# A change to a kernel

A Trainium2 kernel in raw Bass. Each change is traced through the code before it is run; then its result is given, and at the end why.

## The inputs

The reference program's inputs, by name, type and shape:

~~~text
x: float32 [1250, 1024]
src: int32 [20000]
dst: int32 [20000]
edge_weight: float32 [20000]
L0_gnn_wenc: float32 [500, 1024]
L0_gnn_benc: float32 [500]
L0_gnn_wdec: float32 [1024, 500]
L0_gnn_bdec: float32 [1024]
L0_gnn_conv_weight: float32 [500, 500]
L0_gnn_lin_weight: float32 [500, 500]
L0_ffn_rhs: float32 [1024, 1024]
L1_gnn_W1: float32 [1024, 512]
L1_gnn_b1: float32 [512]
L1_gnn_Wg: float32 [4, 1024, 1]
L1_gnn_bg: float32 [4, 1]
L1_ffn_W_r: float32 [1024, 1024]
L1_ffn_W_k: float32 [1024, 1024]
L1_ffn_W_v: float32 [1024, 1024]
L1_ffn_mu_r: float32 [1024]
L1_ffn_mu_k: float32 [1024]
~~~

## The kernel

This version passes the check below. Parts that the changes do not touch are left out, as marked.

~~~python
from contextlib import ExitStack
import concourse.bass as bass
from concourse import mybir
F32 = mybir.dt.float32
BF16 = mybir.dt.bfloat16
I32 = mybir.dt.int32
ALU = mybir.AluOpType
ACT = mybir.ActivationFunctionType
AX = mybir.AxisListType
N, D, E = 1250, 1024, 20000
TN = 125
NT = N // TN
CH = E // TN
EMB = 500
MB = EMB // TN
KD = D // 128
H = 512
STEPS = 4
W = 25
NWIN = N // W
PADN = N + W
HALF = 512
# ... lines 23 to 32 stand in the diff
        def sem(name):
            return ctx.enter_context(nc.semaphore(name))
        def sb(name, shape, dt=F32):
            return ctx.enter_context(nc.sbuf_tensor(name, shape, dt))
        arena = sb("arena", [128, ARENA])
        def at(off, n, rows=TN):
            return arena[0:rows, off:off + n]
        def tiles(off, a, b, rows=TN):
            return at(off, a * b, rows).rearrange("p (a b) -> p a b", b=b)
        edges = tiles(0, 2 * NT, PADN)
        counts = edges[:, NT:2 * NT, :]
        X = tiles(0, NT, D)
        o_tail = NT * D
        raw2 = [at(o_tail + b * D, D, 128) for b in range(2)]
        xT = tiles(o_tail, KD, TN, 128)
        o_a = 2 * NT * PADN
        xlnT = tiles(o_a, KD, N, 128)
        h2 = tiles(o_a, NT, EMB)
# ... lines 51 to 56 left out
        wenc = tiles(o_c, KD, EMB, 128)
# ... lines 58 to 61 left out
        o_d = o_c + KD * H
        hT = tiles(o_d, MB, N)
        qR = at(o_d, KD * D // 2, 128).bitcast(BF16).rearrange("p (k n) -> p k n", k=KD)
        o_e = o_d + NT * H
        xin = [at(o_e + b * D, D) for b in range(2)]
        y = [at(o_e + (2 + b) * D, D) for b in range(2)]
        convw = tiles(o_e, MB, EMB)
        linw = tiles(o_e + 2 * D, MB, EMB)
        raw1 = [at(o_e + b * D, D, 128) for b in range(2)]
        qtile = at(o_e, D // 2).bitcast(BF16)
        b1_row = at(o_e, H)
        tmp = [at(o_e + D + b * H, H) for b in range(2)]
        o_f = o_e + 4 * D
        bdec_row = at(o_f, D)
# ... lines 76 to 82 stand in the diff
        e_f = columns(2, 2).rearrange("p (a c) -> p a c", a=2)
        e_w = columns(4)
        w_part = columns(5, 3).rearrange("p (a c) -> p a c", a=3)
        src_lo, s0, s1, s2, key0, key = (columns(8 + i) for i in range(6))
# ... lines 87 to 94 stand in the diff
        o_l = o_tail + 2 * D
        wr = tiles(o_l, KD, D, 128)
        wv = tiles(o_l + KD * D, KD, D, 128)
        o_m = o_l + 2 * KD * D
        xl = tiles(o_m, KD, PN + 1, 128)
        xkT = tiles(o_m + 2008, KD, PN, 128)
        xrT = tiles(o_m + 4008, KD, PN, 128)
        kact = tiles(o_m + 6008, KD, PN, 128)
        gate = [at(o_m + 8008 + b * D, D) for b in range(2)]
        yl = [at(o_m + 10056 + b * D, D) for b in range(2)]
        mixt = [at(o_m + 12104 + b * PN, PN, 128) for b in range(2)]
        last_col = at(o_m + 12604, KD, 128)
        prod = tmp
        assert o_m + 12612 <= wk_off[2] and wk_off[4] + D <= o_e + D and o_f + 3 * D <= ARENA
        ident = sb("ident", [128, 128])
        identb = sb("identb", [128, 128], BF16)
        ones = sb("ones", [128, 128])
        iota = sb("iota", [128, NT * W], BF16)
# ... lines 113 to 119 left out
        npass_i = sb("npass_i", [128, 1], I32)
        benc_c = sb("benc_c", [128, MB])
        deg_c = sb("deg_c", [128, NT])
        dis_c = sb("dis_c", [128, NT])
# ... lines 124 to 130 left out
        bg_row = sb("bg_row", [128, STEPS])
        mu = sb("mu", [128, 4, KD])
        ps = ctx.enter_context(nc.psum_tensor("ps", [128, 8, HALF], F32))
        def bank(i, n=HALF, rows=TN, o=0):
# ... lines 135 to 149 stand in the diff
        hot_ready, chunk_sum, chunk_added, edges_done = (sem("hot_ready"), sem("chunk_sum"), sem("chunk_added"),
                                                         sem("edges_done"))
        deg_sum, deg_col, deg_root, dis_set = sem("deg_sum"), sem("deg_col"), sem("deg_root"), sem("dis_set")
        dis_diag, dis_row, norm_set = sem("dis_diag"), sem("dis_row"), sem("norm_set")
        mm, mm_out = sem("mm"), sem("mm_out")
        dec_mm, dec_out, xb_ready = sem("dec_mm"), sem("dec_out"), sem("xb_ready")
        rabs, rmax, rmax_all, rscale, rmul, rround, rq = (sem("rabs"), sem("rmax"), sem("rmax_all"), sem("rscale"), sem("rmul"),
                                                    sem("rround"), sem("rq"))
        q_step, q_turned, q_copied = sem("q_step"), sem("q_turned"), sem("q_copied")
        int_mm, int_scaled, x2_ready = sem("int_mm"), sem("int_scaled"), sem("x2_ready")
        g0_mm, g0_out, g0_added, dots = sem("g0_mm"), sem("g0_out"), sem("g0_added"), sem("dots")
        bias_set, diag_set, a_row, tanh_out = sem("bias_set"), sem("diag_set"), sem("a_row"), sem("tanh_out")
        m_set, slot_free, g_mm, g_out, x3_ready = (sem("m_set"), sem("slot_free"), sem("g_mm"), sem("g_out"),
                                                   sem("x3_ready"))
        mu_set, part_mix, mix_k, mix_r = sem("mu_set"), sem("part_mix"), sem("mix_k"), sem("mix_r")
        last_kept, pair_turned, pair_copied, col_set = (sem("last_kept"), sem("pair_turned"), sem("pair_copied"),
                                                        sem("col_set"))
        k_mm, k_relu, k_sq = sem("k_mm"), sem("k_relu"), sem("k_sq")
        r_mm, r_out, v_mm, v_prod, y_out = sem("r_mm"), sem("r_out"), sem("v_mm"), sem("v_prod"), sem("y_out")
        stored = sem("stored")
        x_t = x.rearrange("(t p) d -> p t d", p=TN)
# ... lines 171 to 173 left out
        NM = STEPS * len(GROUPS) * NT
        block = ctx.enter_context(nc.Block())
        @block.sync
        def _(sp):
# ... lines 178 to 196 stand in the diff
            sp.wait_ge(mm, 12 + NT)
            with sp.Fori(0, KD - 1, 2) as k:
                for b in range(2):
# ... lines 200 to 208 stand in the diff
                    sp.dma_start(raw2[b], tile_of(rhs_t, k + b)).then_inc(ld_raw2[b], 16)
            sp.wait_ge(dec_mm, 2 * NT)
            sp.dma_start(w1, W1.rearrange("(k p) m -> p k m", p=128)).then_inc(ld_w1, 16)
            sp.wait_ge(q_turned, NT)
            sp.dma_start(b1_row, b1.partition_broadcast(TN)).then_inc(ld_b1, 16)
            sp.wait_ge(xb_ready, NT)
# ... lines 215 to 227 left out
            with sp.Fori(0, NT) as t:
                sp.wait_ge(y_out, 2 * t + 2)
                sp.dma_start(tile_of(out_t, t), tile_of(X, t)).then_inc(stored, 16)
            sp.wait_ge(stored, 16 * NT)
        @block.gpsimd
        def _(pool):
            pool.memset(eps[:], EPS).then_inc(consts, 1)
            pool.memset(ones[:], 1.0).then_inc(consts, 1)
            pool.memset(ident[:], 0.0).then_inc(consts, 1)
            pool.memset(identb[:], 0.0).then_inc(consts, 1)
            pool.wait_ge(consts, 4)
            for m in (ident, identb):
                pool.affine_select(out=m[:], in_=m[:], compare_op=ALU.not_equal, fill=1.0, base=0,
                                   pattern=[[-1, 128]], channel_multiplier=1).then_inc(consts, 1)
            pool.iota(iota[:], [[1, NT * W]], base=0, channel_multiplier=0,
# ... lines 243 to 266 stand in the diff
                pool.tensor_tensor(xt, xt, tile_of(gA, t), ALU.add).then_inc(g0_added, 1)
            with pool.Fori(0, NT) as t:
                pool.wait_ge(g_out, (STEPS - 1) * NT + t + 1)
                xt = X[:, bass.ds(t, 1), H:D].rearrange("p a d -> p (a d)")
                pool.tensor_tensor(xt, xt, tile_of(gA, t), ALU.add).then_inc(x3_ready, 1)
            with pool.Fori(0, PAIRS) as c:
                for d in range(KD):
                    pool.wait_ge(k_relu, c * KD + d + 1)
                    pool.tensor_tensor(kact[:, d, :], kact[:, d, :], kact[:, d, :], ALU.mult).then_inc(k_sq, 1)
        @block.vector
        def _(dve):
            def stats(xt, n):
                dve.bn_stats(st[0:TN, 0:6], xt[:, 0:HALF]).then_inc(ln_step, 1)
                dve.bn_stats(st[0:TN, 6:12], xt[:, HALF:D]).then_inc(ln_step, 1)
                dve.wait_ge(ln_step, n * 3 + 2)
                dve.bn_aggr(mv[0:TN, :], st[0:TN, :]).then_inc(ln_var, 1)
                dve.wait_ge(ln_std, n + 1)
                dve.reciprocal(rstd[0:TN, :], std[0:TN, :]).then_inc(ln_step, 1)
                dve.wait_ge(ln_step, n * 3 + 3)
            def normalise(dst_ap, xt):
# ... lines 287 to 299 stand in the diff
                ins.then_inc(prep, 1)
                dve.wait_ge(prep, count[0])
            dve.wait_ge(ld_edges, 48)
            then(dve.tensor_copy(e_f, e_int))
            then(dve.tensor_copy(extremes[:, 0, :], e_f[:, 1, :]))
            then(dve.tensor_scalar(extremes[:, 1, :], e_f[:, 1, :], -1.0, None, ALU.mult))
            then(dve.tensor_scalar(s0, e_f[:, 0, :], 1.0 / TN, 0.5 / TN - 0.5, ALU.mult, ALU.add))
            then(dve.tensor_scalar(s1, s0, MAGIC, None, ALU.add))
            then(dve.tensor_scalar(s2, s1, -MAGIC, None, ALU.add))
            then(dve.scalar_tensor_tensor(src_lo, s2, -float(TN), e_f[:, 0, :], ALU.mult, ALU.add))
# ... lines 310 to 322 stand in the diff
            then(dve.tensor_scalar(flag[0:TN, 1:2], flag[0:TN, 0:1], W - 0.5, None, ALU.is_lt))
            then(dve.tensor_scalar(flag[0:TN, 2:3], flag[0:TN, 1:2], -float(NWIN - 1), float(NWIN),
                                   ALU.mult, ALU.add))
            dve.tensor_copy(npass_i[0:TN, :], flag[0:TN, 2:3]).then_inc(npass_set, 1)
            then(dve.tensor_scalar(s1, reduced[:, 1, :], -1.0, flag[0:TN, 1:2], ALU.mult, ALU.mult))
            then(dve.tensor_scalar(flag[0:TN, 3:4], flag[0:TN, 1:2], -1.0, 1.0, ALU.mult, ALU.add))
# ... lines 329 to 348 stand in the diff
                    in_pass[0] += 1
                    ins.then_inc(window_set, 1)
                    dve.wait_ge(window_set, j * 9 + in_pass[0])
                step(dve.tensor_scalar(flag[0:TN, 0:1], win_start[0:TN, bass.ds(j, 1)], flag[0:TN, 3:4], None,
                                       ALU.mult))
                step(dve.tensor_scalar(s2, s1, flag[0:TN, 0:1], None, ALU.add))
                step(dve.tensor_copy(base_i, s2))
                step(dve.tensor_tensor(s0, e_f[:, 1, :], s2, ALU.subtract))
                step(dve.tensor_scalar(s2, s0, -0.5, None, ALU.is_gt))
                step(dve.scalar_tensor_tensor(s2, s0, W - 0.5, s2, ALU.is_lt, ALU.mult))
# ... lines 359 to 386 stand in the diff
                with dve.Fori(0, NT) as s:
                    part = counts[:, bass.ds(s, 1), t0 * TN:(t0 + k) * TN].rearrange("p a n -> p (a n)")
                    dve.scalar_tensor_tensor(part, part, dis_c[0:TN, bass.ds(s, 1)], bank(5 + g, k * TN),
                                             ALU.mult, ALU.mult).then_inc(norm_set, 1)
            for k in range(KD):
                dve.wait_ge(rabs, k + 1)
                if k == 0:
                    dve.tensor_copy(rs_row, raw1[0]).then_inc(rmax, 1)
                else:
                    dve.wait_ge(rmax, k)
                    dve.tensor_tensor(rs_row, raw1[k % 2], rs_row, ALU.max).then_inc(rmax, 1)
            dve.wait_ge(rmax_all, 1)
            dve.tensor_scalar(rs_row, inv_row, 1e-12, 1.0 / 127.0, ALU.max, ALU.mult).then_inc(rscale, 1)
            dve.wait_ge(rscale, 1)
            dve.reciprocal(inv_row, rs_row).then_inc(rscale, 1)
            def round_rhs(k):
                dve.wait_ge(rmul, k + 1)
# ... lines 404 to 411 stand in the diff
                for h in range(2):
                    dve.wait_ge(dec_mm, 2 * t + h + 1)
                    xh = xt[:, h * HALF:(h + 1) * HALF]
                    dve.tensor_tensor(xh, bank(2 * (t % 2) + h), xh, ALU.add).then_inc(dec_out, 1)
                dve.wait_ge(dec_out, 2 * t + 2)
                stats(xt, t + NT)
                dve.wait_ge(q_step, 6 * t)
                normalise(y[0], xt)
                dve.wait_ge(ln_out, t + NT + 1)
                dve.tensor_reduce(amax[0:TN, :], y[0], AX.X, ALU.max,
                                  apply_absolute_value=True).then_inc(q_step, 1)
                dve.wait_ge(q_step, 6 * t + 1)
                dve.tensor_scalar(qscale[0:TN, :], amax[0:TN, :], 1e-12, 1.0 / 127.0, ALU.max, ALU.mult).then_inc(q_step, 1)
                dve.wait_ge(q_step, 6 * t + 2)
                dve.reciprocal(linv[0:TN, :], qscale[0:TN, :]).then_inc(q_step, 1)
                dve.tensor_copy(lscale[0:TN, t:t + 1], qscale[0:TN, :]).then_inc(q_step, 1)
                dve.wait_ge(q_step, 6 * t + 4)
                dve.tensor_scalar(y[0], y[0], linv[0:TN, :], MAGIC, ALU.mult, ALU.add).then_inc(q_step, 1)
# ... lines 430 to 435 stand in the diff
                                             ALU.mult, ALU.add, dot[0:TN, t:t + 1]).then_inc(dots, 1)
            def integer_tile(t):
                if t > 2:
                    dve.wait_ge(dots, 2 * t - 4)
                for h in range(2):
# ... lines 441 to 443 left out
                    dve.scalar_tensor_tensor(tmp[h], bank(h), lscale[0:TN, t:t + 1],
                                             rs_row[0:TN, h * HALF:(h + 1) * HALF], ALU.mult,
                                             ALU.mult).then_inc(int_scaled, 1)
                    dve.wait_ge(int_scaled, 2 * t + h + 1)
                    xh = X[:, t, h * HALF:(h + 1) * HALF]
                    dve.tensor_tensor(xh, xh, tmp[h], ALU.add).then_inc(x2_ready, 1)
                dve.wait_ge(x2_ready, 2 * t + 2)
                stats(X[:, t, :], t + 2 * NT)
                dve.wait_ge(turned, 2 * NT + 2 * t)
                normalise(y[1], X[:, t, :])
            def graph_input(t):
                dve.wait_ge(g0_mm, t + 1)
                dve.tensor_tensor(gA[:, t, :], bank(4), b1_row, ALU.add).then_inc(g0_out, 1)
# ... lines 457 to 471 left out
            for k in range(STEPS):
                g_in, g_next = (gA, gB) if k % 2 == 0 else (gB, gA)
                def matrix_parts(g):
                    t0, cnt = GROUPS[g]
# ... lines 476 to 480 left out
                def new_state(g):
                    t0, cnt = GROUPS[g]
# ... lines 483 to 512 left out
            def pair_norm(c):
                for b in range(2):
                    xt = X[:, 2 * c + b, :]
# ... lines 516 to 518 left out
            def pair_mix(c):
                for i, (mixed, ready) in enumerate(((xkT, mix_k), (xrT, mix_r))):
# ... lines 521 to 524 left out
                    for k in range(KD):
                        dve.wait_ge(part_mix, 2 * KD * c + i * KD + k + 1)
                        dve.scalar_tensor_tensor(mixed[:, k, :], xl[:, k, 1:PN + 1], mu[:, i, k:k + 1],
                                                 mixt[k % 2], ALU.mult, ALU.add).then_inc(ready, 1)
            def pair_out(c):
                for b in range(2):
                    for h in range(2):
# ... lines 532 to 535 left out
                        dve.tensor_tensor(prod[h], bank(6 + h), gate[b][:, h * HALF:(h + 1) * HALF],
                                          ALU.mult).then_inc(v_prod, 1)
                        dve.wait_ge(v_prod, n + 1)
                        xh = X[:, 2 * c + b, h * HALF:(h + 1) * HALF]
                        dve.tensor_tensor(xh, xh, prod[h], ALU.add).then_inc(y_out, 1)
# ... lines 541 to 547 left out
        @block.scalar
        def _(act):
            def root(n):
# ... lines 551 to 579 stand in the diff
                        act.wait_ge(ld_raw1[k % 2], 16 * (k // 2 + 1))
                        act.activation(raw1[k % 2], raw1[k % 2], ACT.Abs).then_inc(rabs, 1)
                for c0, cn in COLS:
                    act.wait_ge(mm, n + 1)
                    act.activation(houtT[:, m, c0:c0 + cn], bank(n % 4, cn), ACT.Copy).then_inc(mm_out, 1)
                    n += 1
            def q_copy(t):
                act.wait_ge(q_turned, t + 1)
                turned_q = ps[:, 4, :].bitcast(BF16)[:, 0:KD * 126].rearrange("p (k n) -> p k n", k=KD)
                act.activation(qT[:, bass.ds(t, 1), :, :].rearrange("p t k n -> p (t k) n"),
                               turned_q[:, :, 0:TN], ACT.Copy).then_inc(q_copied, 1)
            root(NT)
            with act.Fori(0, NT - 1) as t:
                root(t + NT + 1)
                q_copy(t)
            q_copy(NT - 1)
            def x_copy(t):
                for half in range(2):
                    act.wait_ge(g0_mm, t)
                    act.wait_ge(turned, 2 * NT + 2 * t + half + 1)
                    act.activation(xT[:, 4 * half:4 * half + 4, :],
                                   bank(2 + half, 4 * TN, 128).rearrange("p (k n) -> p k n", k=4),
                                   ACT.Copy).then_inc(turned_out, 1)
# ... lines 603 to 608 left out
            with act.Fori(0, STEPS) as k:
                act.wait_ge(bias_set, k + 1)
                act.wait_ge(a_row, k + 1)
                for g, (t0, cnt) in enumerate(GROUPS):
                    with act.Fori(0, NT) as s:
# ... lines 614 to 618 left out
                        act.activation(m, bank(5 + g, cnt * TN), ACT.Tanh,
                                       bias=bias_b[0:TN, bass.ds(s, 1)]).then_inc(tanh_out, 1)
# ... lines 621 to 629 left out
            def mix_terms(c):
                act.wait_ge(pair_copied, 4 * c + 4)
                act.wait_ge(col_set, c + 1)
                for i, ready in enumerate((mix_k, mix_r)):
                    for k in range(KD):
# ... lines 635 to 640 left out
                        act.activation(mixt[k % 2], xl[:, k, 0:PN], ACT.Copy,
                                       scale=mu[:, 2 + i, k:k + 1]).then_inc(part_mix, 1)
                act.wait_ge(mix_r, KD * c + KD)
                act.activation(last_col, xl[:, :, PN], ACT.Copy).then_inc(last_kept, 1)
            def pair_out(c):
# ... lines 646 to 650 left out
                for b in range(2):
                    for h in range(2):
                        act.wait_ge(r_mm, 4 * c + 2 * b + h + 1)
                        act.activation(gate[b][:, h * HALF:(h + 1) * HALF], bank(4 + h),
                                       ACT.Sigmoid).then_inc(r_out, 1)
# ... lines 656 to 668 left out
        def _(pe):
            def turn(tile, banks, done):
                for half in range(2):
                    for k in range(4):
                        f = 4 * half + k
                        t = pe.transpose(bank(banks[half], TN, 128, k * TN), tile[:, f * 128:(f + 1) * 128],
# ... lines 675 to 742 stand in the diff
                    pe.wait_ge(q_copied, t)
                for f in range(KD):
                    last = pe.transpose(ps[:, 4, :].bitcast(BF16)[:, f * 126:f * 126 + TN],
                                        qtile[:, f * 128:(f + 1) * 128], identb[0:TN, 0:TN])
                last.then_inc(q_turned, 1)
            pe.wait_ge(ld_dec, 16)
            pe.wait_ge(mm_out, NG)
            for t in range(NT):
                for h in range(2):
                    if t >= 2:
                        pe.wait_ge(dec_out, 2 * (t - 2) + h + 1)
                    for k in range(MB):
                        last = pe.matmul(bank(2 * (t % 2) + h), houtT[:, k, t * TN:(t + 1) * TN],
                                         wdec[:, k, h * HALF:(h + 1) * HALF], start=(k == 0), stop=(k == MB - 1))
                    last.then_inc(dec_mm, 1)
# ... lines 758 to 760 left out
            def integer_product(t):
                pe.wait_ge(q_copied, t + 1)
                pe.wait_ge(int_scaled, 2 * t)
                for h in range(2):
                    for k in range(KD):
                        lhs = qT[:, bass.ds(t, 1), k, :].rearrange("p t n -> p (t n)")
                        last = pe.matmul(bank(h), lhs, qR[:, k, h * HALF:(h + 1) * HALF],
                                         start=(k == 0), stop=(k == KD - 1))
                    last.then_inc(int_mm, 1)
            def graph_input(t):
                pe.wait_ge(turned_out, 2 * NT + 2 * t + 2)
                pe.wait_ge(g0_out, t)
                for k in range(KD):
                    last = pe.matmul(bank(4), xT[:, k, :], w1[:, k, :], start=(k == 0), stop=(k == KD - 1))
# ... lines 775 to 793 left out
            with pe.Fori(0, STEPS, 2) as k2:
                for i in range(2):
# ... lines 796 to 799 left out
                    for t in range(NT):
                        last = pe.matmul(bank(5 + t // 4, TN, TN, (t % 4) * TN), ones[0:TN, 0:TN], diag[:, t, :],
                                         start=True, stop=True, skip_group_check=True)
                    last.then_inc(a_row, 1)
                    for g, (t0, cnt) in enumerate(GROUPS):
                        for s in range(NT):
                            pe.wait_ge(m_set, k * (len(GROUPS) * NT) + g * NT + s + 1)
                            for d in range(cnt):
# ... lines 808 to 810 left out
                                last = pe.matmul(bank(t % 5), mring[:, s, d * TN:(d + 1) * TN], g_in[:, s, :],
# ... lines 812 to 819 left out
            def pair_products(c, more):
                pe.wait_ge(pair_copied, 4 * c + 4)
                for d in range(KD):
                    if d >= 4:
                        pe.wait_ge(k_relu, KD * c + d - 3)
                    for k in range(KD):
                        if d == 0:
                            pe.wait_ge(mix_k, KD * c + k + 1)
                        last = pe.matmul(bank(d % 4, PN, 128), wk[k][:, d * 128:(d + 1) * 128], xkT[:, k, :],
                                         start=(k == 0), stop=(k == KD - 1))
                    last.then_inc(k_mm, 1)
                for b in range(2):
                    for h in range(2):
                        pe.wait_ge(r_out, 4 * c + max(2 * b + h - 1, 0))
                        for k in range(KD):
                            if b == 0 and h == 0:
                                pe.wait_ge(mix_r, KD * c + k + 1)
                            last = pe.matmul(bank(4 + h), xrT[:, k, b * TN:(b + 1) * TN],
# ... lines 838 to 842 left out
                for b in range(2):
                    for h in range(2):
                        pe.wait_ge(v_prod, 4 * c + max(2 * b + h - 1, 0))
                        for d in range(KD):
                            if b == 0 and h == 0:
                                pe.wait_ge(k_sq, KD * c + d + 1)
                            last = pe.matmul(bank(6 + h), kact[:, d, b * TN:(b + 1) * TN],
# ... lines 850 to 887 left out
~~~

## The check

Each version is built for the chip and then run in the instruction-level simulator with its race detector on. The run must end, and the outputs must be finite and agree with the reference within bounds. A version can fail by a data race, a semaphore race, a deadlock, NaN or inf, wrong values, a read of memory that it has not written, or a refusal by the build. The simulator fills memory that was never written with NaN and refuses most reads of bytes that still belong to an earlier tile. The race detector takes semaphore waits and drains, with what follows from them, as order. Queue order serves between TensorE's matmuls and transposes, except in the row-tile case below; on another engine it does not order a compute instruction's write after an earlier compute instruction's read, whatever the distance. It also counts as data races, when nothing orders them, two engines on one PSUM bank and 32-partition quadrant, reads included; two matmuls from different row tiles of one tiling mode into one bank and quadrant; and two Pool instructions in which different Q7 cores both read or both write the same 16 partitions, the cores being counted from each operand's start partition. A wait on an engine's compute instruction covers its earlier compute instructions. Most reads of SBUF or PSUM bytes last written under another tensor's name are refused, padding included.

## Change 1, to the kernel above

~~~diff
--- before.py
+++ after.py
@@ -23,10 +23,15 @@
 MAGIC = float(3 << 22)
 EPS = 1e-5
 COLS = [(0, 418), (418, 416), (834, 416)]
+SLOTS = 4
+DENSE = 3 * MB * KD + NT * MB
+X_PARTS = [(0, 1), (1, 2), (3, 7)]
 GROUPS = [(0, 4), (4, 4), (8, 2)]
 PAIRS = NT // 2
 PN = 2 * TN
-ARENA = 52124
+ARENA = 52350
+def group_end(n):
+    return KD * min(n + 1, 12) + MB * max(n + 1 - 12, 0)
 def build(nc, x, src, dst, edge_w, wenc_t, benc, wdec_t, bdec, conv, lin_t, rhs, W1, b1, Wg, bg,
           Wr_t, Wk_t, Wv_t, mu_r, mu_k, out):
     with ExitStack() as ctx:
@@ -76,7 +81,8 @@
         rs_row = at(o_f + D, D, 128)
         inv_row = at(o_f + 2 * D, D, 128)
         wg_row = [at(o_f + b * D, D) for b in range(2)]
-        deg_pick = tiles(o_f + D, NT, TN)
+        deg_sum_rows = at(o_f + 2 * D, N)
+        dis_diags = tiles(o_f + 2 * D, NT, TN)
         def columns(i, k=1):
             return at(o_f + i * CH, k * CH)
         e_int = columns(0, 2).bitcast(I32).rearrange("p (a c) -> p a c", a=2)
@@ -87,8 +93,9 @@
         base_i = columns(14).bitcast(I32)
         extremes = at(o_d, 2 * CH).rearrange("p (a c) -> p a c", a=2)
         reduced = at(o_d + 2 * CH, 2 * CH).rearrange("p (a c) -> p a c", a=2)
-        lo_hot = [at(o_d + 1000 + b * 252, 252).bitcast(BF16).rearrange("p (a s) -> p a s", a=4) for b in range(2)]
-        win_hot = [at(o_d + 1600 + b * NT * W // 2, NT * W // 2).bitcast(BF16) for b in range(2)]
+        as_bf16 = at(o_d + 4 * CH, CH // 2).bitcast(BF16)
+        lo_hot = at(o_e + 2 * D, SLOTS * 252).bitcast(BF16).rearrange("p (b a s) -> p b a s", b=SLOTS, a=4)
+        win_hot = at(o_e + 2 * D + SLOTS * 252, SLOTS * 125).bitcast(BF16).rearrange("p (b w) -> p b w", b=SLOTS)
         wk_off = [o_tail, o_tail + D] + [o_d + 2154 + i * D for i in range(3)] + \
                  [o_e + 2 * D, o_e + 3 * D, o_f + 2 * D]
         wk = [at(o, D, 128) for o in wk_off]
@@ -135,15 +142,18 @@
             return ps[0:rows, i, o:o + n]
         def tile_of(a, t):
             return a[:, bass.ds(t, 1), :].rearrange("p a d -> p (a d)")
-        ld_edges, ld_enc, ld_convlin, ld_dec = sem("ld_edges"), sem("ld_enc"), sem("ld_convlin"), sem("ld_dec")
+        ld_edges, ld_enc, ld_conv, ld_lin, ld_dec = (sem("ld_edges"), sem("ld_enc"), sem("ld_conv"),
+                                                       sem("ld_lin"), sem("ld_dec"))
         ld_x = [sem("ld_x0"), sem("ld_x1")]
-        ld_X = [sem("ld_Xa"), sem("ld_Xb")]
+        ld_X = [sem(f"ld_X{i}") for i in range(len(X_PARTS))]
         ld_raw1 = [sem("ld_raw1_0"), sem("ld_raw1_1")]
         ld_raw2 = [sem("ld_raw2_0"), sem("ld_raw2_1")]
         ld_w1, ld_b1, ld_small, ld_bdec = sem("ld_w1"), sem("ld_b1"), sem("ld_small"), sem("ld_bdec")
         ld_wg = [sem("ld_wg0"), sem("ld_wg1")]
         ld_wk, ld_wr, ld_wv = sem("ld_wk"), sem("ld_wr"), sem("ld_wv")
         consts = sem("consts")
+        matrices_zero, plain_ready, part01_ready, part2_ready, deg_rows = (
+            sem("matrices_zero"), sem("plain_ready"), sem("part01_ready"), sem("part2_ready"), sem("deg_rows"))
         ln_var, ln_std, ln_step, ln_out = sem("ln_var"), sem("ln_std"), sem("ln_step"), sem("ln_out")
         turned, turned_out = sem("turned"), sem("turned_out")
         prep, prep_max, npass_set, window_set = sem("prep"), sem("prep_max"), sem("npass_set"), sem("window_set")
@@ -178,19 +188,19 @@
             sp.dma_start(e_int[:, 0, :], src).then_inc(ld_edges, 16)
             sp.dma_start(e_int[:, 1, :], dst).then_inc(ld_edges, 16)
             sp.dma_start(e_w, edge_w).then_inc(ld_edges, 16)
-            with sp.Fori(0, NT - 1, 2) as t:
-                for b in range(2):
-                    sp.wait_ge(ln_out, t)
-                    sp.dma_start(xin[b], tile_of(x_t, t + b)).then_inc(ld_x[b], 16)
+            for t in range(NT):
+                if t >= 2:
+                    sp.wait_ge(ln_out, t - 1)
+                sp.dma_start(xin[t % 2], x_t[:, t, :]).then_inc(ld_x[t % 2], 16)
             sp.dma_start(wenc, wenc_t.rearrange("(k p) m -> p k m", p=128)).then_inc(ld_enc, 16)
             sp.dma_start(benc_c[0:TN, :], benc).then_inc(ld_enc, 16)
             sp.dma_start(bg_row[0:TN, :], bg.partition_broadcast(TN)).then_inc(ld_small, 16)
             sp.dma_start(mu[:, 0, :], mu_k).then_inc(ld_small, 16)
             sp.dma_start(mu[:, 1, :], mu_r).then_inc(ld_small, 16)
-            sp.wait_ge(turned, 2 * NT)
-            sp.dma_start(convw, conv.rearrange("(k p) m -> p k m", p=TN)).then_inc(ld_convlin, 16)
-            sp.dma_start(linw, lin_t.rearrange("(k p) m -> p k m", p=TN)).then_inc(ld_convlin, 16)
+            sp.wait_ge(ln_out, NT)
+            sp.dma_start(convw, conv.rearrange("(k p) m -> p k m", p=TN)).then_inc(ld_conv, 16)
             sp.wait_ge(edges_done, 1)
+            sp.dma_start(linw, lin_t.rearrange("(k p) m -> p k m", p=TN)).then_inc(ld_lin, 16)
             sp.dma_start(bdec_row, bdec.partition_broadcast(TN)).then_inc(ld_bdec, 16)
             sp.wait_ge(mm, 12)
             sp.dma_start(wdec, wdec_t.rearrange("(k p) m -> p k m", p=TN)).then_inc(ld_dec, 16)
@@ -200,9 +210,8 @@
                     sp.wait_ge(rmax, k)
                     sp.dma_start(raw1[b], tile_of(rhs_t, k + b)).then_inc(ld_raw1[b], 16)
             sp.wait_ge(mm, NG)
-            for half in range(2):
-                part = slice(half * NT // 2, (half + 1) * NT // 2)
-                sp.dma_start(X[:, part, :], x_t[:, part, :]).then_inc(ld_X[half], 16)
+            for i, (t0, k) in enumerate(X_PARTS):
+                sp.dma_start(X[:, t0:t0 + k, :], x_t[:, t0:t0 + k, :]).then_inc(ld_X[i], 16)
             with sp.Fori(0, KD - 1, 2) as k:
                 for b in range(2):
                     sp.wait_ge(rq, k)
@@ -243,24 +252,37 @@
                       allow_small_or_imprecise_dtypes=True).then_inc(consts, 1)
             pool.iota(win_start[:], [[W, NWIN]], base=0, channel_multiplier=0,
                       allow_small_or_imprecise_dtypes=True).then_inc(consts, 1)
-            pool.memset(edges[:, 0:NT, :], 0.0).then_inc(chunk_added, 1)
-            pool.memset(edges[:, NT:, :], 0.0).then_inc(chunk_added, 1)
             pool.wait_ge(prep, 3)
             pool.partition_all_reduce(reduced, extremes, TN, bass.bass_isa.ReduceOp.max).then_inc(prep_max, 1)
+            pool.memset(edges[:, 0:NT, :], 0.0).then_inc(matrices_zero, 1)
+            pool.memset(edges[:, NT:, :], 0.0).then_inc(matrices_zero, 1)
+            pool.wait_ge(npass_set, 1)
+            npass = pool.value_load(npass_i[0:1, 0:1], min_val=1, max_val=NWIN)
+            with pool.Fori(0, npass) as j:
+                with pool.Fori(0, CH - SLOTS + 1, SLOTS) as c:
+                    for b in range(SLOTS):
+                        pool.wait_ge(plain_ready, j * CH + c + b + 1)
+                        pool.tensor_tensor(lo_hot[:, b, 2, 0:TN], lo_hot[:, b, 3, 0:TN],
+                                           w_part[:, 2, bass.ds(c + b, 1)].to_broadcast([TN, TN]),
+                                           ALU.mult).then_inc(part2_ready, 1)
+            pool.wait_ge(edges_done, 1)
+            pool.tensor_tensor(deg_sum_rows, counts[:, 0, 0:N], counts[:, 1, 0:N], ALU.add).then_inc(deg_rows, 1)
+            for s in range(2, NT):
+                pool.wait_ge(deg_rows, s - 1)
+                pool.tensor_tensor(deg_sum_rows, deg_sum_rows, counts[:, s, 0:N], ALU.add).then_inc(deg_rows, 1)
             pool.wait_ge(rmax, KD)
+            pool.wait_ge(dis_row, 1)
             pool.partition_all_reduce(inv_row, rs_row, 128, bass.bass_isa.ReduceOp.absmax).then_inc(rmax_all, 1)
-            def add_bdec(half):
-                pool.wait_ge(ld_bdec, 16)
-                pool.wait_ge(ld_X[half], 16)
-                with pool.Fori(0, NT // 2) as t:
-                    xt = tile_of(X, t + half * (NT // 2))
-                    pool.tensor_tensor(xt, xt, bdec_row, ALU.add).then_inc(xb_ready, 1)
-            add_bdec(0)
+            pool.wait_ge(ld_bdec, 16)
             pool.wait_ge(rscale, 2)
-            for k in range(KD):
-                pool.wait_ge(ld_raw2[k % 2], 16 * (k // 2 + 1))
-                pool.tensor_tensor(raw2[k % 2], raw2[k % 2], inv_row, ALU.mult).then_inc(rmul, 1)
-            add_bdec(1)
+            for t in range(NT):
+                for i, (t0, _) in enumerate(X_PARTS):
+                    if t == t0:
+                        pool.wait_ge(ld_X[i], 16)
+                pool.tensor_tensor(X[:, t, :], X[:, t, :], bdec_row, ALU.add).then_inc(xb_ready, 1)
+                if t < KD:
+                    pool.wait_ge(ld_raw2[t % 2], 16 * (t // 2 + 1))
+                    pool.tensor_tensor(raw2[t % 2], raw2[t % 2], inv_row, ALU.mult).then_inc(rmul, 1)
             with pool.Fori(0, NT) as t:
                 pool.wait_ge(g0_out, t + 1)
                 xt = X[:, bass.ds(t, 1), 0:H].rearrange("p a d -> p (a d)")
@@ -287,13 +309,6 @@
                 dve.tensor_scalar(dst_ap, xt, mv[0:TN, 0:1], rstd[0:TN, :],
                                   ALU.subtract, ALU.mult).then_inc(ln_out, 1)
             dve.wait_ge(consts, 8)
-            for t in range(NT):
-                b = t % 2
-                dve.wait_ge(ld_x[b], 16 * (t // 2 + 1))
-                stats(xin[b], t)
-                if t >= 2:
-                    dve.wait_ge(turned, 2 * t - 2)
-                normalise(y[b], xin[b])
             count = [0]
             def then(ins):
                 count[0] += 1
@@ -310,13 +325,19 @@
             then(dve.tensor_scalar(key0, s2, float(W), 1.0, ALU.mult, ALU.add))
             rest = e_w
             for p in range(3):
-                as_bf16 = win_hot[0][:, 0:CH]
                 then(dve.tensor_copy(as_bf16, rest))
                 then(dve.tensor_copy(w_part[:, p, :], as_bf16))
                 if p < 2:
                     left = [s0, s1][p]
                     then(dve.tensor_tensor(left, rest, w_part[:, p, :], ALU.subtract))
                     rest = left
+            for t in range(NT):
+                b = t % 2
+                dve.wait_ge(ld_x[b], 16 * (t // 2 + 1))
+                stats(xin[b], t)
+                if t >= 2:
+                    dve.wait_ge(turned, 2 * t - 2)
+                normalise(y[b], xin[b])
             dve.wait_ge(prep_max, 1)
             then(dve.tensor_tensor(s0, reduced[:, 0, :], reduced[:, 1, :], ALU.add))
             then(dve.tensor_reduce(flag[0:TN, 0:1], s0, AX.X, ALU.max))
@@ -329,20 +350,19 @@
             dve.wait_ge(npass_set, 1)
             npass = dve.value_load(npass_i[0:1, 0:1], min_val=1, max_val=NWIN)
             def hots(c, b):
-                for p in range(3):
-                    dve.tensor_scalar(lo_hot[b][:, p, 0:TN], iota[0:TN, 0:TN], src_lo[:, bass.ds(c, 1)],
-                                      w_part[:, p, bass.ds(c, 1)], ALU.is_equal, ALU.mult)
-                dve.tensor_scalar(lo_hot[b][:, 3, 0:TN], iota[0:TN, 0:TN], src_lo[:, bass.ds(c, 1)], None,
-                                  ALU.is_equal)
-                dve.tensor_scalar(win_hot[b], iota[0:TN, :], key[:, bass.ds(c, 1)], None,
+                dve.tensor_scalar(lo_hot[:, b, 3, 0:TN], iota[0:TN, 0:TN], src_lo[:, bass.ds(c, 1)], None,
+                                  ALU.is_equal).then_inc(plain_ready, 1)
+                dve.tensor_scalar(win_hot[:, b, :], iota[0:TN, :], key[:, bass.ds(c, 1)], None,
                                   ALU.is_equal).then_inc(hot_ready, 1)
             def add_chunk(c, b, i):
                 start = dve.value_load(base_i[0:1, bass.ds(c, 1)], min_val=0, max_val=N - 1)
                 dve.wait_ge(chunk_sum, i + 1)
-                dve.wait_ge(chunk_added, i + 2)
+                dve.wait_ge(chunk_added, i)
                 window = edges[:, :, bass.ds(start, W)]
                 dve.tensor_tensor(window, bank(4 + b, 2 * NT * W).rearrange("p (a w) -> p a w", w=W),
                                   window, ALU.add).then_inc(chunk_added, 1)
+            dve.wait_ge(turned, 2 * NT)
+            dve.wait_ge(matrices_zero, 2)
             with dve.Fori(0, npass) as j:
                 in_pass = [0]
                 def step(ins):
@@ -359,28 +379,25 @@
                 step(dve.tensor_tensor(s0, s0, key0, ALU.add))
                 step(dve.tensor_tensor(s0, s0, s2, ALU.mult))
                 step(dve.tensor_scalar(key, s0, -1.0, None, ALU.add))
-                hots(0, 0)
-                with dve.Fori(0, CH - 2, 2) as c:
-                    for b in range(2):
-                        hots(c + b + 1, 1 - b)
-                        add_chunk(c + b, b, j * CH + c + b)
-                hots(CH - 1, 1)
-                for b in range(2):
-                    add_chunk(CH - 2 + b, b, j * CH + CH - 2 + b)
-            dve.wait_ge(chunk_added, npass * CH + 2)
+                for c in range(SLOTS - 1):
+                    hots(c, c)
+                hots(SLOTS - 1, SLOTS - 1)
+                add_chunk(0, 0, j * CH)
+                with dve.Fori(SLOTS, CH - SLOTS + 1, SLOTS) as c:
+                    for b in range(SLOTS):
+                        hots(c + b, b)
+                        add_chunk(c + b - SLOTS + 1, (b + 1) % SLOTS, j * CH + c + b - SLOTS + 1)
+                for c in range(CH - SLOTS + 1, CH):
+                    add_chunk(c, c % SLOTS, j * CH + c)
+            dve.wait_ge(chunk_added, npass * CH)
             dve.memset(flag[0:TN, 0:1], 0.0).then_inc(edges_done, 1)
             dve.wait_ge(deg_sum, 1)
-            for t in range(NT):
-                dve.tensor_tensor_reduce(deg_pick[:, t, :], bank(5 + t // 4, TN, TN, (t % 4) * TN),
-                                         ident[0:TN, 0:TN], 1.0, 0.0, ALU.mult, ALU.add,
-                                         deg_c[0:TN, t:t + 1]).then_inc(deg_col, 1)
-            dve.wait_ge(deg_col, NT)
-            dve.tensor_scalar(deg_c[0:TN, :], deg_c[0:TN, :], 1.0, None, ALU.max).then_inc(deg_col, 1)
+            dve.tensor_scalar(deg_c[0:TN, :], bank(4, NT), 1.0, None, ALU.max).then_inc(deg_col, 1)
             dve.wait_ge(deg_root, 1)
             dve.reciprocal(dis_c[0:TN, :], deg_c[0:TN, :]).then_inc(dis_set, 1)
             dve.wait_ge(dis_set, 1)
             for t in range(NT):
-                dve.tensor_scalar(deg_pick[:, t, :], ident[0:TN, 0:TN], dis_c[0:TN, t:t + 1], None,
+                dve.tensor_scalar(dis_diags[:, t, :], ident[0:TN, 0:TN], dis_c[0:TN, t:t + 1], None,
                                   ALU.mult).then_inc(dis_diag, 1)
             dve.wait_ge(dis_row, 1)
             for g, (t0, k) in enumerate(GROUPS):
@@ -404,8 +421,6 @@
                 dve.tensor_scalar(raw2[k % 2], raw2[k % 2], MAGIC, None, ALU.add).then_inc(rround, 1)
                 dve.wait_ge(rround, k + 1)
                 dve.tensor_scalar(qR[:, k, :], raw2[k % 2], -MAGIC, None, ALU.add).then_inc(rq, 1)
-            for k in range(KD):
-                round_rhs(k)
             for t in range(NT):
                 xt = X[:, t, :]
                 dve.wait_ge(xb_ready, t + 1)
@@ -430,6 +445,8 @@
                 dve.wait_ge(q_step, 6 * t + 5)
                 dve.wait_ge(q_turned, t)
                 dve.tensor_scalar(qtile, y[0], -MAGIC, None, ALU.add).then_inc(q_step, 1)
+                if t < KD:
+                    round_rhs(t)
             def dot_products(gt, k, t):
                 for i, (dot, junk) in enumerate(((dot_a, tmp[0]), (dot_b, tmp[1]))):
                     dve.tensor_tensor_reduce(junk, gt, wg_row[k % 2][:, i * H:(i + 1) * H], 1.0, 0.0,
@@ -551,29 +568,47 @@
                 act.wait_ge(ln_var, n + 1)
                 act.activation(std[0:TN, :], mv[0:TN, 1:2], ACT.Sqrt, bias=eps[0:TN, :]).then_inc(ln_std, 1)
             act.wait_ge(consts, 8)
-            with act.Fori(0, NT - 1, 2) as t:
-                for b in range(2):
-                    root(t + b)
-                    for half in range(2):
-                        act.wait_ge(turned, 2 * t + 2 * b + half + 1)
-                        act.activation(
-                            xlnT[:, 4 * half:4 * half + 4, bass.ds((t + b) * TN, TN)],
-                            bank(2 * b + half, 4 * TN, 128).rearrange("p (k n) -> p k n", k=4),
-                            ACT.Copy).then_inc(turned_out, 1)
-            act.wait_ge(deg_col, NT + 1)
-            act.activation(deg_c[0:TN, :], deg_c[0:TN, :], ACT.Sqrt).then_inc(deg_root, 1)
+            for t in range(NT):
+                root(t)
+                for half in range(2):
+                    act.wait_ge(turned, 2 * t + half + 1)
+                    act.activation(xlnT[:, 4 * half:4 * half + 4, t * TN:(t + 1) * TN],
+                                   bank(2 * (t % 2) + half, 4 * TN, 128).rearrange("p (k n) -> p k n", k=4),
+                                   ACT.Copy).then_inc(turned_out, 1)
+            def weigh(c, b, i):
+                act.wait_ge(plain_ready, i + 1)
+                for p in range(2):
+                    last = act.activation(lo_hot[:, b, p, 0:TN], lo_hot[:, b, 3, 0:TN], ACT.Copy,
+                                          scale=w_part[:, p, bass.ds(c, 1)])
+                last.then_inc(part01_ready, 1)
+            def group_out(n):
+                act.wait_ge(mm, n + 1)
+                if n < 12:
+                    c0, cn = COLS[n // MB]
+                    m = n % MB
+                    act.activation(hT[:, m, c0:c0 + cn], bank(n % 4, cn), ACT.Sigmoid,
+                                   bias=benc_c[0:TN, m:m + 1]).then_inc(mm_out, 1)
+                else:
+                    act.activation(h2[:, n - 12, :], bank(n % 4, EMB), ACT.Copy).then_inc(mm_out, 1)
             act.wait_ge(ld_enc, 32)
             n = 0
-            for c0, cn in COLS:
-                for m in range(MB):
-                    act.wait_ge(mm, n + 1)
-                    act.activation(hT[:, m, c0:c0 + cn], bank(n % 4, cn), ACT.Sigmoid,
-                                   bias=benc_c[0:TN, m:m + 1]).then_inc(mm_out, 1)
+            for c in range(CH):
+                weigh(c, c % SLOTS, c)
+                while n < 12 + NT and group_end(n) * CH <= (c - 2) * DENSE:
+                    group_out(n)
                     n += 1
-            for t in range(NT):
-                act.wait_ge(mm, n + 1)
-                act.activation(h2[:, t, :], bank(n % 4, EMB), ACT.Copy).then_inc(mm_out, 1)
+            while n < 12 + NT:
+                group_out(n)
                 n += 1
+            act.wait_ge(npass_set, 1)
+            npass = act.value_load(npass_i[0:1, 0:1], min_val=1, max_val=NWIN)
+            with act.If(npass > 1):
+                with act.Fori(1, npass) as j:
+                    with act.Fori(0, CH - SLOTS + 1, SLOTS) as c:
+                        for b in range(SLOTS):
+                            weigh(c + b, b, j * CH + c + b)
+            act.wait_ge(deg_col, 1)
+            act.activation(deg_c[0:TN, :], deg_c[0:TN, :], ACT.Sqrt).then_inc(deg_root, 1)
             for m in range(MB):
                 if m < KD // 4:
                     for k in range(4 * m, 4 * m + 4):
@@ -675,68 +710,93 @@
                                          ident[0:TN, 0:TN])
                     t.then_inc(done, 1)
             pe.wait_ge(consts, 8)
-            with pe.Fori(0, NT - 1, 2) as t:
-                for b in range(2):
-                    pe.wait_ge(ln_out, t + b + 1)
-                    pe.wait_ge(turned_out, 2 * t)
-                    turn(y[b], (2 * b, 2 * b + 1), turned)
+            for t in range(NT):
+                b = t % 2
+                pe.wait_ge(ln_out, t + 1)
+                if t >= 2:
+                    pe.wait_ge(turned_out, 2 * t - 2)
+                turn(y[b], (2 * b, 2 * b + 1), turned)
+            def chunk_product(b, i):
+                pe.wait_ge(part01_ready, i + 1)
+                pe.wait_ge(part2_ready, i + 1)
+                pe.wait_ge(hot_ready, i + 1)
+                for p in range(3):
+                    pe.matmul(bank(4 + b, NT * W), lo_hot[:, b, p, 0:TN], win_hot[:, b, :],
+                              start=(p == 0), stop=(p == 2), skip_group_check=True)
+                pe.matmul(bank(4 + b, NT * W, TN, NT * W), lo_hot[:, b, 3, 0:TN], win_hot[:, b, :],
+                          start=False, stop=True, skip_group_check=True).then_inc(chunk_sum, 1)
+            def dense_product(i):
+                if i < 12 * KD:
+                    n, k = divmod(i, KD)
+                    c0, cn = COLS[n // MB]
+                    m = n % MB
+                    if i == 0:
+                        pe.wait_ge(ld_enc, 32)
+                        pe.wait_ge(turned_out, 2 * NT)
+                    if k == 0 and n >= 4:
+                        pe.wait_ge(mm_out, n - 3)
+                    last = pe.matmul(bank(n % 4, cn), wenc[:, k, m * TN:(m + 1) * TN],
+                                     xlnT[:, k, c0:c0 + cn], start=(k == 0), stop=(k == KD - 1))
+                    if k == KD - 1:
+                        last.then_inc(mm, 1)
+                else:
+                    t, k = divmod(i - 12 * KD, MB)
+                    n = 12 + t
+                    if t == 0 and k == 0:
+                        pe.wait_ge(ld_conv, 16)
+                        pe.wait_ge(mm_out, 12)
+                    elif k == 0:
+                        pe.wait_ge(mm_out, n - 3)
+                    last = pe.matmul(bank(n % 4, EMB), hT[:, k, t * TN:(t + 1) * TN], convw[:, k, :],
+                                     start=(k == 0), stop=(k == MB - 1))
+                    if k == MB - 1:
+                        last.then_inc(mm, 1)
+            for c in range(CH):
+                if c >= SLOTS:
+                    pe.wait_ge(chunk_added, c - SLOTS + 1)
+                chunk_product(c % SLOTS, c)
+                for i in range(c * DENSE // CH, (c + 1) * DENSE // CH):
+                    dense_product(i)
             pe.wait_ge(npass_set, 1)
             npass = pe.value_load(npass_i[0:1, 0:1], min_val=1, max_val=NWIN)
-            with pe.Fori(0, npass) as j:
-                with pe.Fori(0, CH, 2) as c:
-                    for b in range(2):
-                        pe.wait_ge(hot_ready, j * CH + c + b + 1)
-                        pe.wait_ge(chunk_added, j * CH + c + b + 1)
-                        for p in range(3):
-                            pe.matmul(bank(4 + b, NT * W), lo_hot[b][:, p, 0:TN], win_hot[b],
-                                      start=(p == 0), stop=(p == 2), skip_group_check=True)
-                        pe.matmul(bank(4 + b, NT * W, TN, NT * W), lo_hot[b][:, 3, 0:TN], win_hot[b],
-                                  start=False, stop=True, skip_group_check=True).then_inc(chunk_sum, 1)
-            pe.wait_ge(chunk_added, npass * CH + 2)
-            for g, (t0, k) in enumerate(GROUPS):
-                for s in range(NT):
-                    last = pe.matmul(bank(5 + g, k * TN), ones[0:TN, 0:TN],
-                                     counts[:, s, t0 * TN:(t0 + k) * TN], start=(s == 0), stop=(s == NT - 1))
-            last.then_inc(deg_sum, 1)
-            pe.wait_ge(ld_enc, 32)
-            pe.wait_ge(turned_out, 2 * NT)
-            n = 0
-            for c0, cn in COLS:
-                for m in range(MB):
-                    if n >= 4:
-                        pe.wait_ge(mm_out, n - 3)
-                    for k in range(KD):
-                        last = pe.matmul(bank(n % 4, cn), wenc[:, k, m * TN:(m + 1) * TN],
-                                         xlnT[:, k, c0:c0 + cn], start=(k == 0), stop=(k == KD - 1))
+            with pe.If(npass > 1):
+                with pe.Fori(1, npass) as j:
+                    with pe.Fori(0, CH - SLOTS + 1, SLOTS) as c:
+                        for b in range(SLOTS):
+                            pe.wait_ge(chunk_added, j * CH + c + b - SLOTS + 1)
+                            chunk_product(b, j * CH + c + b)
+            def degrees():
+                pe.wait_ge(deg_rows, NT - 1)
+                for t in range(NT):
+                    last = pe.matmul(bank(4, 1, TN, t), deg_sum_rows[:, t * TN:(t + 1) * TN], ones[0:TN, 0:1],
+                                     start=True, stop=True, skip_group_check=True)
+                last.then_inc(deg_sum, 1)
+            def root_rows():
+                pe.wait_ge(dis_diag, NT)
+                for t in range(NT):
+                    last = pe.matmul(bank(5 + t // 4, TN, TN, (t % 4) * TN), ones[0:TN, 0:TN],
+                                     dis_diags[:, t, :], start=True, stop=True, skip_group_check=True)
+                last.then_inc(dis_row, 1)
+            pe.wait_ge(edges_done, 1)
+            n = 12 + NT
+            pe.wait_ge(mm_out, n)
+            for m in range(MB):
+                for i, (c0, cn) in enumerate(COLS):
+                    pe.wait_ge(mm_out, n - 3)
+                    for s in range(NT):
+                        pe.matmul(bank(n % 4, cn), h2[:, s, m * TN:(m + 1) * TN],
+                                  edges[:, s, c0:c0 + cn], start=(s == 0), stop=False)
+                    if n == 12 + NT:
+                        pe.wait_ge(ld_lin, 16)
+                    for k in range(MB):
+                        last = pe.matmul(bank(n % 4, cn), linw[:, k, m * TN:(m + 1) * TN], hT[:, k, c0:c0 + cn],
+                                         start=False, stop=(k == MB - 1))
                     last.then_inc(mm, 1)
                     n += 1
-                    if n == 2:
-                        pe.wait_ge(dis_diag, NT)
-                        for t in range(NT):
-                            last = pe.matmul(bank(5 + t // 4, TN, TN, (t % 4) * TN), ones[0:TN, 0:TN],
-                                             deg_pick[:, t, :], start=True, stop=True, skip_group_check=True)
-                        last.then_inc(dis_row, 1)
-            pe.wait_ge(ld_convlin, 32)
-            pe.wait_ge(mm_out, 12)
-            for t in range(NT):
-                pe.wait_ge(mm_out, n - 3)
-                for k in range(MB):
-                    last = pe.matmul(bank(n % 4, EMB), hT[:, k, t * TN:(t + 1) * TN], convw[:, k, :],
-                                     start=(k == 0), stop=(k == MB - 1))
-                last.then_inc(mm, 1)
-                n += 1
-            pe.wait_ge(mm_out, n)
-            for m in range(MB):
-                for c0, cn in COLS:
-                    pe.wait_ge(mm_out, n - 3)
-                    for k in range(MB):
-                        pe.matmul(bank(n % 4, cn), linw[:, k, m * TN:(m + 1) * TN], hT[:, k, c0:c0 + cn],
-                                  start=(k == 0), stop=False)
-                    for s in range(NT):
-                        last = pe.matmul(bank(n % 4, cn), h2[:, s, m * TN:(m + 1) * TN],
-                                         edges[:, s, c0:c0 + cn], start=False, stop=(s == NT - 1))
-                    last.then_inc(mm, 1)
-                    n += 1
+                    if (m, i) == (1, 0):
+                        degrees()
+                    if (m, i) == (1, 2):
+                        root_rows()
             def turn_q(t):
                 pe.wait_ge(q_step, 6 * t + 6)
                 if t:
~~~

### Trace

1. Hunks, in order.
 - Constants: SLOTS=4, DENSE=3*4*8+10*4=136, X_PARTS, ARENA 52124 to 52350, `group_end`.
 - Arena views: `deg_sum_rows` and `dis_diags` at o_f+2D; `as_bf16` at o_d+640; `lo_hot`/`win_hot` with four slots at o_e+2D.
 - Semaphores: ld_conv, ld_lin, three ld_X, matrices_zero, plain_ready, part01_ready, part2_ready, deg_rows.
 - SP: xin loop unrolled; convw after ln_out NT; linw after edges_done; X in three parts.
 - Pool: memsets moved; part 2 of the weights; row sums of counts; bdec and raw2 interleaved.
 - DVE: layer norm after the edge prep; four-slot pipeline; degrees read from bank 4; `round_rhs` interleaved.
 - ACT: `weigh` and `group_out` interleaved; deg_col wait becomes 1.
 - PE: chunk products on banks 4 to 7, dense products on 0 to 3; `degrees()` and `root_rows()` moved into the third group loop.

2. Space. N=1250, NT=10, KD=8, CH=160. ARENA grows by 226 floats, 904 bytes per partition. The other tensors are partly left out, so no total can be formed. Inside the arena, `deg_sum_rows` ends at o_f+2048+1250=o_f+3298. `lo_hot` takes 4*252=1008 floats and `win_hot` 500, ending at o_e+3556, inside o_e+4096.

3. Do `lo_hot`/`win_hot` overwrite y[0] and y[1] (o_e+2048 to o_e+4096) while PE still transposes them? `dve.wait_ge(turned, 2 * NT)` precedes the first `hots`, and ACT and Pool write only after plain_ready. linw later covers the same bytes, and its load follows edges_done, which follows chunk_added and so every chunk_sum. Both directions are ordered.

4. hT starts at o_d, where extremes, reduced and `as_bf16` lie. ACT's first write to hT follows mm 1; dense product 0 follows chunk 0, which waited for hot_ready 1, after all DVE prep. That closes the overlap. convw covers xin; `sp.wait_ge(ln_out, NT)` covers the last normalise and the earlier reads of xin.

5. Slot reuse in the chunk pipeline. At c=4, b=0: `hots(4, 0)` rewrites slot 0; `add_chunk(0, 0, ..)` ran before it and waited for chunk_sum 1, so PE has finished reading slot 0. Middle trip: `hots(115, 3)` comes after add_chunk(111), which waits for chunk_sum 112. Last: add_chunk for 157, 158, 159 after hots(159). PE waits `chunk_added` c-3 before refilling bank 4+c%4. At c=4 that is 1, the add of chunk 0. Closed by these counts.

6. Could the interleaved dense work lock? Product i=96 needs mm_out 12 and is issued after chunk 114 (114*136//160=96, 115*136//160=97). ACT issues group_out(11) once 96*160=15360 <= (c-2)*136, so at c=115. Before it stands `weigh(115)`, needing plain_ready 116; hots(115) needs only add_chunk(111), whose chunk_sum 112 is long issued. No cycle here.

7. PSUM in this phase: chunk banks 4 to 7 against dense banks 0 to 3 are disjoint. The layer-norm transposes use 0 to 3, and dense product 0 waits for turned_out 20. The three weighted products use start on p=0, which clears the bank's bits; the fourth (start=False) writes columns 250 to 499, whose bits are clear, so it overwrites, as the Trainium skill describes for groups sharing a bank on disjoint columns.

8. Degrees. Pool starts after edges_done, sums the ten rows with `deg_rows` waits 1 to 8 between adds, and PE waits for 9. Ten one-column products go to bank 4, and DVE reads it after deg_sum. `dis_diags` reuses the bytes after that same wait. inv_row reuses them once Pool has passed `pool.wait_ge(dis_row, 1)`. Memory order holds.

9. The moved producers of deg_sum and dis_row need the wait graph. The removed PE block issued dis_row at `if n == 2`, far ahead of the third group loop. Now PE enters with n=22 and `pe.wait_ge(mm_out, 22)`. Per group it waits `mm_out` n-3: n=22 wants 19, 23 wants 20, 24 wants 21, 25 wants 22. All are met, since ACT emitted 22 outputs before its own third loop. After n=25, (m,i)=(1,0), `degrees()` runs.
 The next group, n=26, wants mm_out 23. n=27 wants 24, and only after n=27, (m,i)=(1,2), does `root_rows()` raise dis_row.

10. Who gives mm_out 23? ACT, after `act.wait_ge(deg_col, 1)` (met through degrees) and the square root, enters m=0. Because 0 < KD//4 = 2, it first runs k=0..3 of the absolute values, each behind `act.wait_ge(ld_raw1[k % 2], 16 * (k // 2 + 1))`. Only then comes `act.wait_ge(mm, n + 1)` and the copy that increments mm_out to 23.
 k=0 and k=1 need 16 on each semaphore: SP loads both with `sp.wait_ge(rmax, 0)`. k=2 needs ld_raw1[0] at 32.

11. Who gives that 32? SP's second trip, k=2, stands behind `sp.wait_ge(rmax, k)`, so rmax 2. rmax is incremented only by DVE's `for k in range(KD)` loop, printed after `dve.wait_ge(dis_row, 1)` and the norm_set loops. DVE sits at dis_row 1 with rmax at 0, although rabs is already 2.

12. Cycle: PE at n=26 waits for mm_out 23; ACT waits at k=2 for ld_raw1[0] 32; SP waits for rmax 2; DVE waits for dis_row 1; dis_row comes from PE two groups later. Does anything else increment one of these? dis_row has a single increment, in root_rows. The printed mm_out increments before ACT's third loop are in `group_out`, 22 calls. Other rmax increments do not appear, and a printed wait on DVE's in-order stream precedes the loop. Pool waits too, at `rmax` KD. No engine can break it, whatever the timing or npass.

13. Remaining places, briefly. X_PARTS loads follow mm NG, after all reads of edges. The bdec/raw2 interleave puts xb_ready t+1 before rmul t+1, and DVE's tile t then round_rhs(t) consume in that order; raw2 refills follow rq. Pool's part 2 reads `lo_hot[:, b, 3, ..]` after plain_ready. None of these fails sooner.

14. Weighing. The memory hazards examined close with named waits. The cycle of step 12 is certain on every schedule, arises from moving dis_row from two groups into the encoder to after group 27 while ACT's raw1 work stays ahead of group 22's copy, and is met before any output is stored. The forecast is a hang.

Verdict before the run: it deadlocks (chance of passing: 3 in 100).

### Result

The version deadlocked.

~~~text
DeadlockException: Deadlock detected!
simulate(): machine quiescent with 52 timeline(s) still parked — deadlock:
  core 0 I-287: parked on SemWait { wait: SyncWait { sync_type: semaphore, id: 156, ant_name: Some("rmax"), wait_mode: sem_ge_imm, wait_value: Some(8), wait_reg: None }, receive_overhead_ns: 8 }
  core 0 I-3249: parked on SemWait { wait: SyncWait { sync_type: semaphore, id: 110, ant_name: Some("ld_raw1_0"), wait_mode: sem_ge_imm, wait_value: Some(32), wait_reg: None }, receive_overhead_ns: 8 }
[cut]
~~~

## Trying a fix

Steps 9 to 12 found this fault. The printed entries, before the cut, show ACT's wait for `ld_raw1_0` at 32 and Pool's for `rmax` at 8 (KD). `root_rows()` must raise `dis_row` before PE's group 26 waits for `mm_out` 23.

~~~diff
--- before.py
+++ after.py
@@ -796,5 +796,5 @@
                     if (m, i) == (1, 0):
                         degrees()
-                    if (m, i) == (1, 2):
+                    if (m, i) == (1, 0):
                         root_rows()
             def turn_q(t):
~~~

After group 25, PE has needed only `mm_out` 22. `degrees()` lets DVE and ACT reach `dis_diag` NT, and `root_rows()` then raises `dis_row`, which frees `rmax`, the raw1 loads and `mm_out` 23. Banks 4 and 5 to 7 stay apart from group banks 0 to 3, and no space or count changes. The risk is a later fault that the deadlock hid, likely only in left-out lines; the printed `rmul` and `xb_ready` waits close. Chance of passing: 87 in 100.

The patched version passed the check.

The pass confirms that raising dis_row before group 26 ends the deadlock; the patched version was not run on a chip. The patch cures the cycle, but gives up groups 26 and 27 between `degrees()` and `root_rows()`, so PE waits for dis_diag with no product between. Putting `degrees()` at (0, 2) could restore one group. "must raise" is too strong: it holds only while DVE's `rmax` loop follows `dve.wait_ge(dis_row, 1)`.

## Why change 1 failed

The deciding rule comes from the code: each engine takes its stream in order, and a ring of waits, each standing before the increment that the next one needs, never opens. Before the change, `root_rows()`'s work stood at `if n == 2` in the encoder, far ahead of the third group loop, so DVE was released early. The Trainium skill's page on debugging hangs names unsatisfiable waits as a cause, so a chip would hang too (not run).

The trace in hindsight. Steps 9 to 12 decided it, and their counts hold when recounted. Step 12's claim of a single dis_row increment rests on the printed lines, with some left out; the hang and the pass after moving that increment agree with it. Step 13's "after all reads of edges" is wider than the printed lines show, since `counts` is the second half of `edges` and its later readers are left out. The order before the X loads needs only the first half: X's 10240 floats end before `counts` begins at 12750. The patched version's pass also shows that the overlaps closed in steps 3 to 8 do not fail the simulator there; it settles nothing about the chip.

To carry over. When an increment is moved later in one engine's stream, follow every wait that depended on its old place, through the loads and the other engines' in-order work, back to the waits that now stand before it.
